# A change to a kernel

A Trainium2 kernel in raw Bass. Each change is traced through the code before it is run; then its result is given, and at the end why.

## The inputs

From the reference program:

~~~python
kernel_name = 'mk_macaron_d4_jaxref_r8_1ab274'
~~~

The reference program's inputs, by name, type and shape:

~~~text
L0_attn_x: float32 [1, 2048, 128]
L0_attn_w_qkv: float32 [128, 384]
L0_attn_w_out: float32 [128, 128]
L0_attn_pos_bias: float32 [44, 16]
L0_attn_scale_embed: float32 [44, 8]
L0_attn_if_gain: float32 [16]
L0_ffn_w_gate: float32 [352, 128]
L0_ffn_w_up: float32 [352, 128]
L0_ffn_w_down: float32 [128, 352]
L1_attn_wq: float32 [128, 128]
L1_attn_bq: float32 [128]
L1_attn_wk: float32 [128, 128]
L1_attn_bk: float32 [128]
L1_attn_wv: float32 [128, 128]
L1_attn_bv: float32 [128]
L1_attn_wo: float32 [128, 128]
L1_attn_bo: float32 [128]
L1_ffn_wqkv: float32 [2, 128, 1536]
L1_ffn_q_scale: float32 [2, 64]
L1_ffn_k_scale: float32 [2, 64]
L1_ffn_wo: float32 [2, 512, 128]
L1_ffn_ln_g: float32 [2, 128]
L1_ffn_ln_b: float32 [2, 128]
L1_ffn_w1: float32 [2, 128, 682]
L1_ffn_b1: float32 [2, 682]
L1_ffn_w2: float32 [2, 341, 128]
L1_ffn_b2: float32 [2, 128]
L2_attn_Wq: float32 [128, 128]
L2_attn_bq: float32 [128]
L2_attn_Wk: float32 [128, 128]
L2_attn_bk: float32 [128]
L2_attn_Wv: float32 [128, 128]
L2_attn_bv: float32 [128]
L2_attn_Wo: float32 [128, 128]
L2_attn_bo: float32 [128]
L2_ffn_w_router: float32 [8, 128]
L2_ffn_w1: float32 [128, 2048]
L2_ffn_w2: float32 [2048, 128]
L3_attn_Wq: float32 [128, 128]
L3_attn_bq: float32 [128]
L3_attn_Wk: float32 [128, 128]
L3_attn_bk: float32 [128]
L3_attn_Wv: float32 [128, 128]
L3_attn_bv: float32 [128]
L3_attn_Wp: float32 [128, 128]
L3_attn_bp: float32 [128]
L3_attn_rel_bias_table: float32 [32, 16]
L3_ffn_Wr: float32 [128, 8]
L3_ffn_br: float32 [8]
L3_ffn_W1: float32 [8, 128, 512]
L3_ffn_b1: float32 [8, 512]
L3_ffn_W2: float32 [8, 512, 128]
L3_ffn_b2: float32 [8, 128]
~~~

## The kernel

This version passes the check below. Parts that the changes do not touch are left out, as marked.

~~~python
from contextlib import ExitStack
import numpy as np
import concourse.bass as bass
from concourse import mybir
ALU = mybir.AluOpType
ACT = mybir.ActivationFunctionType
AXX = mybir.AxisListType.X
F32 = mybir.dt.float32
BF16 = mybir.dt.bfloat16
I32 = mybir.dt.int32
N = 2048
NT = 16
OFFS = list(range(41)) + [128, 48, 192]
NJ = len(OFFS)
PAD = 192
NEG = -1.0e30
# ... lines 17 to 19 left out
def const_arrays():
    f = np.float32
    c = {}
    ident = np.eye(128, dtype=f)
# ... lines 24 to 29 left out
    c["c_mats"] = np.concatenate([ident, ident[::-1], shift, carry, blk, blk8], axis=1)
# ... lines 31 to 40 left out
    first = np.where((np.arange(128)[:, None] < 64) & (j < 64), f(NEG), band).astype(f)
    c["c_band"] = np.concatenate([band, first], axis=1)
# ... lines 43 to 61 left out
    copy = np.arange(128) // 8 % 4
    c["c_rep"] = np.stack([copy == 0, -1.0 * (copy >= 2), -1.0 * (copy % 2 == 1), copy > 0], 1).astype(f)
# ... lines 64 to 78 left out
class Queue:
    def __init__(self, sem):
        self.sem, self.count, self.items, self.waited = sem, 0, [], {}
    def wait(self, *tokens):
        for t in tokens:
            if not t:
                continue
            if isinstance(t, list):
                self.wait(*t)
            elif self.waited.get(t[0].num, 0) < t[1]:
                self.waited[t[0].num] = t[1]
                self.items.append(lambda e, t=t: e.wait_ge(t[0], t[1]))
    def do(self, fn, *tokens):
        self.wait(*tokens)
# ... lines 93 to 99 left out
    def ts(self, o, a, s1, s2, op0, op1, *w):
        if op1 is None:
            return self.do(lambda e: e.tensor_scalar(o, a, s1, None, op0), *w)
        return self.do(lambda e: e.tensor_scalar(o, a, s1, s2, op0, op1), *w)
# ... lines 104 to 107 left out
    def copy(self, o, a, *w):
        return self.do(lambda e: e.tensor_copy(o, a), *w)
# ... lines 110 to 121 left out
    def tr(self, parts, ident, *w):
        def fn(e):
            for o, a in parts:
                k = a.shape[0]
                last = e.transpose(o, a, ident[0:k, 0:k])
            return last
        return self.do(fn, *w)
class DmaSem:
    def __init__(self, sem):
        self.sem, self.count = sem, 0
    def load(self, q, o, a, *w):
        q.wait(*w)
        self.count += 16
        q.items.append(lambda e: e.dma_start(o, a).then_inc(self.sem, 16))
        return (self.sem, self.count)
# ... lines 137 to 139 left out
    def f32(self, *shape, parts=128):
        n = int(np.prod(shape))
        a = self.t[0:parts, self.at:self.at + n]
        self.at += n + (n & 1)
        assert self.at <= self.size, ("arena", self.at, self.size)
        return shaped(a, shape)
# ... lines 146 to 164 left out
def build(nc, I, out, scr):
    ctx = ExitStack()
    with ctx:
        def sb(name, n):
            return ctx.enter_context(nc.sbuf_tensor(name, [128, n], F32))
        def sem(name):
            return ctx.enter_context(nc.semaphore(name))
        g = Prog()
        g.I, g.scr = I, scr
        g.X = shaped(sb("X", 2048)[:, :], (NT, 128))
        g.XN = shaped(sb("XN", 2048)[:, :], (NT, 128))
        g.XT = sb("XT", 2052)
        g.C = sb("C", 128 * 4 + 16 + 128)
        g.identb = ctx.enter_context(nc.sbuf_tensor("identb", [128, 128], BF16))
        g.st = shaped(sb("st", 96)[:, :], (NT, 6))
# ... lines 180 to 187 left out
        g.free = [None] * 8
        g.early = {}
        g.near_bias = None
        V, A, G, P, S = (Queue(sem(n)) for n in ("s_dve", "s_act", "s_pool", "s_pe", "s_sp"))
        g.V, g.A, g.G, g.P, g.S = V, A, G, P, S
        g.l0_ready = False
        g.d_x, g.d_c, g.d_w, g.d_out, g.d_scr, g.d_w2 = (
            DmaSem(sem(n)) for n in ("d_x", "d_c", "d_w", "d_out", "d_scr", "d_w2"))
        g.d_st = [DmaSem(sem("d_st%d" % i)) for i in range(2)]
        g.d_ms = [DmaSem(sem("d_ms%d" % i)) for i in range(4)]
        g.d_ps = [DmaSem(sem("d_ps%d" % i)) for i in range(4)]
        g.d_h, g.d_r, g.d_b = (DmaSem(sem(n)) for n in ("d_h", "d_r", "d_b"))
        g.t_x = g.d_x.load(S, g.X, I["L0_attn_x"])
        g.t_c = g.d_c.load(S, g.C[:, :], I["c_mats"])
        g.ident, g.anti, g.shift, g.carry = (g.C[:, 128 * i:128 * i + 128] for i in range(4))
# ... lines 203 to 210 stand in the diff
            g.ar.at = 0
            stage(g)
            barrier(g)
        t = g.d_out.load(S, out, g.X, g.V.now(), g.A.now(), g.G.now())
        S.wait(t, *[(d.sem, d.count) for d in [g.d_scr] + g.d_ps])
        block = ctx.enter_context(nc.Block())
        @block.vector
        def _(e):
            for f in V.items:
                f(e)
        @block.scalar
        def _(e):
            for f in A.items:
                f(e)
        @block.gpsimd
# ... lines 226 to 237 left out
def barrier(g):
    tokens = [q.now() for q in (g.V, g.A, g.G, g.P)]
    for q in (g.V, g.A, g.G, g.P, g.S):
        q.wait(*tokens)
    g.free = [None] * 8
def statistics(g, src, c, *w):
    V, G = g.V, g.G
    ts = [V.do(lambda e, k=k: e.bn_stats(g.st[:, 4 * c + k, :], src[k]), *w) for k in range(4)]
    for k in range(4):
        t = V.do(lambda e, k=k: e.bn_aggr(g.mv[:, 4 * c + k, :], g.st[:, 4 * c + k, :]), ts[k])
    cols = slice(4 * c, 4 * c + 4)
    t = V.ts(g.rs[:, cols], g.mv[:, cols, 1], 1e-5, None, ALU.add, None, t)
    return G.tt(g.rs[:, cols], g.rs[:, cols], g.half[:, cols], ALU.pow, t, g.t_half)
def center(g, src, dst, c, t):
    return [g.V.ts(dst[k], src[k], g.mv[:, 4 * c + k, 0:1], g.rs[:, 4 * c + k:4 * c + k + 1], ALU.subtract, ALU.mult, t)
            for k in range(4)]
def settled(g, c, *w):
    g.early[c] = statistics(g, [g.X[:, 4 * c + k, :] for k in range(4)], c, *w)
def normalize(g, src, dst, *w):
    def four(a, c):
        return [a[:, 4 * c + k, :] for k in range(4)]
    out = []
    early, g.early = g.early, {}
    def stat(c):
        return early[c] if c in early else statistics(g, four(src, c), c, *w)
    t = stat(0)
    for c in range(1, 5):
        n = stat(c) if c < 4 else None
        out += center(g, four(src, c - 1), four(dst, c - 1), c - 1, t)
        t = n
    return out
def turn(g, src, dst, ready, scale=None, bias=None, shifted=False, banks=(0, 1)):
    A, V, P = g.A, g.V, g.P
    out = []
    for c in range(4):
        b = banks[c % len(banks)]
        t = P.tr([(g.bank[b][:, 128 * k:128 * k + 128], src[:, 4 * c + k, :]) for k in range(4)],
                 g.ident, g.free[b], ready[4 * c:4 * c + 4])
        cols = slice(512 * c, 512 * c + 512)
        if shifted:
            a = A.act(dst[0:64, cols], g.bank[b][0:64, :], ACT.Copy, t)
            v = V.copy(dst[64:128, 512 * c + 1:512 * c + 513], g.bank[b][64:128, :], t)
            g.free[b] = [a, v]
            out.append([a, v])
        elif scale is not None:
            g.free[b] = A.act(dst[:, cols], g.bank[b], ACT.Identity, t, scale=scale, bias=bias)
            out.append(g.free[b])
        else:
            g.free[b] = A.act(dst[:, cols], g.bank[b], ACT.Copy, t)
            out.append(g.free[b])
    return out
def quant(g, dst, src, ng, m, *w):
    V, G = g.V, g.G
    a, b, c, s, r = m
    sh = [128, ng, 16]
    ai = c.bitcast(I32)
    t = V.red(s, src, ALU.max, *w, mag=True)
    t1 = V.ts(r, s, (1.0 / 6.0) * (1.0 + 2.0 ** -22), 1e-12, ALU.mult, ALU.max, t)
    ts = V.ts(s, s, 1.0 / 6.0, 1e-12, ALU.mult, ALU.max, t)
    t = V.recip(r, r, t1)
    t = V.tt(a, src, bc(r, sh, 2), ALU.mult, t)
    t2 = V.stt(b, a, SPLIT, a, ALU.mult, ALU.subtract, t)
    t3 = g.A.act(c, a, ACT.Abs, t)
    t3 = V.ts(ai, c, 1.0, None, ALU.is_lt, None, t3)
    t2 = V.stt(b, a, SPLIT, b, ALU.mult, ALU.subtract, t2)
    t4 = V.ts(a, a, MAGIC, -MAGIC, ALU.add, ALU.add, t2, t3)
    t = V.do(lambda e: e.copy_predicated(b, ai, a), t4)
    return V.tt(dst, b, bc(s, sh, 2), ALU.mult, t, ts)
# ... lines 306 to 311 stand in the diff
        g.wgu = g.wr.f32(704)
        g.wdt = g.wr.f32(3, 128)
# ... lines 314 to 319 stand in the diff
                t = g.d_w.load(S, wq[0:r, 3 * k + m, :], g.I[name][128 * m:128 * m + r, :], tz)
        t = g.d_w.load(S, W[:, 768:1120], g.I["L0_ffn_w_down"])
        m = (ar.f32(70, 16), ar.f32(70, 16), ar.f32(70, 16), ar.f32(70), ar.f32(70))
        w3 = W.rearrange("p (a b) -> p a b", b=16)
        t = quant(g, w3, w3, 70, m, t)
        for k in range(2):
            tp = P.tr([(g.bank[k][:, 128 * m:128 * m + min(128, 352 - 128 * m)], wq[0:min(128, 352 - 128 * m), 3 * k + m, :])
                       for m in range(3)], g.ident, t)
            A.act(g.wgu[:, 352 * k:352 * k + 352], g.bank[k][:, 0:352], ACT.Copy, tp)
        tp = P.tr([(g.bank[2][0:min(128, 352 - 128 * m), 128 * m:128 * m + 128],
                    W[:, 768 + 128 * m:768 + min(352, 128 * m + 128)]) for m in range(3)], g.ident)
        A.act(g.wdt[:, 0:2, :], g.bank[2][:, 0:256].rearrange("p (a b) -> p a b", a=2), ACT.Copy, tp)
        t = A.act(g.wdt[0:96, 2, :], g.bank[2][0:96, 256:384], ACT.Copy, tp)
        g.free[0:3] = [t] * 3
    H = ar.f32(2, 4, 352)
# ... lines 335 to 341 stand in the diff
        mm = [z[:, 0:32] for z in m[0]]
        t = quant(g, x4, x4, 32, mm, tn[4 * c:4 * c + 4], V.now())
        tx += [t] * 4
    tT = turn(g, g.XN, g.XT, tx)
    hfree = [None, None]
    sgfree = [None, None]
    tfree = [None, None]
    th, tq, ty = {}, {}, {}
    def up(c):
        for k in range(4):
            i = 4 * c + k
            b = 2 + 2 * (i % 2)
            lt = g.XT[:, 128 * i:128 * i + 128]
            tg = P.mm([(g.bank[b][:, 0:352], lt, g.wgu[:, 0:352], True, True)], g.free[b], tT[c])
            tu = P.mm([(g.bank[b + 1][:, 0:352], lt, g.wgu[:, 352:704], True, True)], g.free[b + 1])
            g.free[b] = A.act(SG[:, i % 2, :], g.bank[b][:, 0:352], ACT.Silu, tg, sgfree[i % 2])
# ... lines 358 to 360 left out
        th[c] = t
    def round_h(c):
        h3 = H[:, c % 2, :, :].rearrange("p a (b k) -> p (a b) k", k=16)
        tq[c] = quant(g, h3, h3, 88, m[0], th[c], V.now())
    def down(c):
        for m3 in range(3):
            r = min(128, 352 - 128 * m3)
            b = 6 + m3 % 2
            t = P.tr([(g.bank[b][0:r, 128 * k:128 * k + 128], H[:, c % 2, k, 128 * m3:128 * m3 + r]) for k in range(4)],
                     g.ident, tq[c], g.free[b])
# ... lines 371 to 381 left out
    def add(c):
        t = ty[c]
        xs = g.X[:, 4 * c:4 * c + 4, :].rearrange("p a b -> p (a b)")
        g.free[c % 2] = V.stt(xs, g.bank[c % 2], 0.5, xs, ALU.mult, ALU.add, t)
        settled(g, c, g.free[c % 2])
# ... lines 387 to 393 left out
def l0_attn(g):
    V, A, G, P, S = g.V, g.A, g.G, g.P, g.S
    ar = g.ar
    I = g.I
# ... lines 398 to 404 left out
    W2 = ar.f32(NJ, 32)
# ... lines 406 to 411 left out
    PR = [PR[:, i, :] for i in range(7)] + [g.XN[:, 4 * i:4 * i + 4, :].rearrange("p a b -> p (a b)") for i in range(4)]
    PV = [PV[:, i, :] for i in range(8)] + [g.XT[:, 512 * i:512 * i + 512] for i in range(4)]
    S8 = ar.f32(6, 512)
    SM = ar.f32(4, NJ, 16)
    mx = ar.f32(4, 16)
    sm = ar.f32(4, 16)
    EP = ar.bf16(4, NJ, 3, 16)
    ET = ar.bf16(2, NJ // 2, 512, parts=96)
    YT = ar.f32(512)
    g.d_w.load(S, W[:, 0:384], I["L0_attn_w_qkv"])
    g.d_w.load(S, W[:, 384:512], I["L0_attn_w_out"])
    g.d_w.load(S, posb, I["h_posb"])
    g.d_w.load(S, se, I["h_se"])
    g.d_w.load(S, gain, I["h_gain"])
    g.d_w.load(S, lmask, I["c_lmask"])
    tw = g.d_w.load(S, sel32, I["c_sel"])
# ... lines 428 to 441 stand in the diff
            b = 2 + k
            t = P.mm([(g.bank[b], W[:, 128 * k:128 * k + 128], g.XT[:, 512 * c:512 * c + 512], True, True)],
                     g.free[b], tT[c], tw)
            d = dst[:, o + 512 * c:o + 512 * c + 512]
            g.free[b] = A.act(d, g.bank[b], ACT.Copy, t) if k != 2 else V.copy(d, g.bank[b], t)
        tq.append([g.free[2], g.free[3], g.free[4]])
    g.free[2] = g.free[3] = [g.free[2], g.free[3]]
    prf, pvf = [tq[3]] * 11, [tq[3]] * NPR
    s8f, etf = [None] * 6, [None] * 2
    ts8, tet, tx = ({} for _ in range(3))
    f = {"npr": 0, "sm": None, "ep": None, "yt": None}
    def score_steps(c):
        made = {}
        def product(j):
            s = f["npr"] % 11
# ... lines 457 to 461 left out
        def gather(j, first, last):
# ... lines 463 to 465 left out
            prf[s] = P.mm([(g.bank[b][p:p + 32, :], W2[:, j, :], PR[s], j % 2 == 0, j % 2 == 1)],
                          t, g.free[b] if first else None, tW)
# ... lines 468 to 472 left out
        for gr in range(6):
            x = [j for j in [8 * gr + x for x in (0, 2, 4, 6, 1, 3, 5, 7)] if j < NJ]
            js += [(j, i == 0, i == len(x) - 1) for i, j in enumerate(x)]
# ... lines 476 to 482 left out
    def soft_steps(c):
        flat = "p a b -> p (a b)"
        tkn = {}
        def lift(k):
# ... lines 487 to 489 left out
            t = P.tr(parts, g.ident, [ts8[c, gr] for gr in range(6)], g.free[2])
# ... lines 491 to 510 left out
        def drop(n):
            v = g.bank[4].bitcast(BF16)[0:96, 0:512]
            t = P.tr([(v[:, 128 * k:128 * k + 128], EP[:, k, 2 * n:2 * n + 2, :, :].rearrange("p a b c -> p (a b c)"))
                      for k in range(4)], g.identb, [tkn[k] for k in range(4)], g.free[4])
# ... lines 515 to 530 left out
    def value_steps(c):
# ... lines 532 to 549 left out
        def close():
# ... lines 551 to 554 left out
            f["yt"] = P.tr([(g.bank[4][:, 128 * k:128 * k + 128], YT[:, 128 * k:128 * k + 128]) for k in range(4)],
                           g.ident, t, g.free[4])
            xs = g.X[:, 4 * c:4 * c + 4, :].rearrange("p a b -> p (a b)")
# ... lines 558 to 571 left out
def weave(*lists):
    order = sorted((a + (b - a) * (i + 0.5) / len(x), k, i) for k, (x, a, b) in enumerate(lists) for i in range(len(x)))
    for _, k, i in order:
        lists[k][0][i]()
class Steps:
    LAG = 0.08
    def __init__(self, g, banks):
        self.g, self.banks = g, list(banks)
        self.all, self.by, self.token, self.bank = [], {}, {}, {}
        self.left = {b: [] for b in self.banks}
    def add(self, key, q, us, rank, emit, after, opens=0, closes=None, table=None):
        s = {"key": key, "q": q, "us": us, "rank": rank, "emit": emit, "after": [k for k in after if k is not None],
             "opens": opens, "closes": closes, "table": table}
        self.all.append(s)
        self.by[key] = s
    def order(self):
        todo = sorted(self.all, key=lambda s: s["rank"])
# ... lines 589 to 591 left out
        while todo:
            best = None
            for s in todo:
# ... lines 595 to 598 left out
                if s["opens"]:
# ... lines 600 to 605 left out
                if best is None or t < best[0] - 1e-9:
# ... lines 607 to 611 left out
            if s["q"] != "dma":
# ... lines 613 to 615 left out
            if s["opens"]:
                del idle[b]
                held[s["key"]] = [b, s["opens"], 0.0]
# ... lines 619 to 628 left out
    def emit(self):
        pending = {b: self.g.free[b] for b in self.banks}
        users = {}
        for _, s in self.order():
            w = [self.token[k] for k in s["after"]]
            if s["opens"]:
                self.bank[s["key"]] = s["bank"]
                w.append(pending[s["bank"]])
                users[s["key"]] = []
            self.token[s["key"]] = s["emit"](w)
            if s["closes"]:
                users[s["closes"]].append(self.token[s["key"]])
                pending[self.bank[s["closes"]]] = users[s["closes"]]
def l1_ffn(g):
    V, A, G, P, S = g.V, g.A, g.G, g.P, g.S
    ar = g.ar
    I = g.I
    tn = normalize(g, g.X, g.XN)
    band = ar.bf16(2, 128)
    b32 = ar.f32(2, 128)
    tband = V.copy(band, b32, g.d_b.load(S, b32, I["c_band"]))
    XF = g.XN
    wts = []
# ... lines 652 to 672 stand in the diff
    T2 = ar.f32(2, 1024)
    SQ = ar.f32(2, 1024)
    QT = ar.f32(2, 4, 128)
    VS = ar.f32(6, 512)
    VB = ar.f32(6, 512)
    rn = ar.f32(4, 16)
    nb = ar.f32(2, 8)
    rs = ar.f32(3, 8)
    PB = ar.f32(3, 8, 128)
    PT = ar.f32(2, 8, 128)
    OT = ar.f32(2, 4, 128)
    H2 = ar.f32(2, 4, 128)
    XC = ar.f32(4, 64)
    GS = ar.f32(3, 512)
    HT = ar.f32(2, 3, 512)
    XH = ar.f32(2, 512)
    vsem = g.d_ps + g.d_st
    tz = [V.fill(g.XT[64:128, 0:1], 0.0), G.fill(KTA[:, :, 0:64], 0.0),
          G.fill(VB[0:64, 0, :], 0.0)]
    sets = [(0, 1)]
    st = Steps(g, [b for b in range(8) if b not in sum(sets, ())])
    tok, bank = st.token, st.bank
# ... lines 695 to 703 stand in the diff
        w4 = [("in", 4 * c + k) for k in range(4)] if l == 0 else [("final", 0, c)]
        own, over = (slice(512 * c, 512 * c + 512), slice(512 * c + 1, 512 * c + 513))
        used = [] if l == 0 else [("proj", 0, i, j) for i in range(4 * c, min(16, 4 * c + 5)) for j in range(3)]
        rank = 100 * tile(l, 4 * c) - 250
        def trn(w):
            b = bank["turn", l, c]
            return P.tr([(g.bank[b][:, 128 * k:128 * k + 128], XF[:, 4 * c + k, :]) for k in range(4)], g.ident, w)
        st.add(("turn", l, c), "pe", 0.5, rank, trn, w4, opens=2)
        st.add(("own", l, c), "act", 0.6, rank,
               lambda w: A.act(g.XT[0:64, own], g.bank[bank["turn", l, c]][0:64, :], ACT.Copy, w),
               [("turn", l, c)] + used, closes=("turn", l, c))
        st.add(("over", l, c), "dve", 0.7, rank,
               lambda w: V.copy(g.XT[64:128, over], g.bank[bank["turn", l, c]][64:128, :], w),
               [("turn", l, c), "zero"] + used, closes=("turn", l, c))
    def tables(l, i):
        n = tile(l, i)
        s, rank = n % 4, 100 * n - 150
        prev = [] if n < 4 else [("rot",) + divmod(n - 4, 16) + (j,) for j in range(2)]
        st.add(("rq", l, i), "dma", 2.2, rank,
# ... lines 723 to 734 stand in the diff
        def before(k, key):
            return [(key,) + divmod(n - k, 16)] if n >= k else []
        def mm(j):
            def f(w):
                return P.mm([(g.bank[bank["proj", l, i, j]], x, wts[l]["WQ"][:, 512 * j:512 * j + 512], True, True)], w)
            st.add(("proj", l, i, j), "pe", 0.87, rank + j, f, need, opens=2 if j < 2 else 1)
        def square(j):
            st.add(("sq", l, i, j), "act", 0.6, rank + j,
                   lambda w: A.act(s2[:, 512 * j:512 * j + 512], g.bank[bank["proj", l, i, j]], ACT.Square, w),
                   [("proj", l, i, j)] + before(2, "norm"), closes=("proj", l, i, j))
        def rotate(j):
            def f(w):
                src = g.bank[bank["proj", l, i, j]].rearrange("p (h d) -> p h d", h=8)
                o1 = q3[:, 512 * j:512 * j + 512].rearrange("p (h d) -> p h d", h=8)
                o2 = t2[:, 512 * j:512 * j + 512].rearrange("p (h d) -> p h d", h=8)
# ... lines 750 to 752 left out
            st.add(("rot", l, i, j), "dve", 1.36, rank + 10 + j, f,
                   [("proj", l, i, j), ("sq", l, i, j), ("scaled", l, i)] + before(3, "turnq") + before(3, "turnk") +
                   ([("add",) + divmod(n - 2, 16) + (j,)] if n >= 2 else []), closes=("proj", l, i, j))
# ... lines 756 to 767 left out
        def power(w):
            t = G.tt(r, r, g.half[:, :], ALU.pow, w, g.t_half)
            return G.ts(r, r, 1e12, None, ALU.min, None, t)
# ... lines 771 to 775 left out
        st.add(("v", l, i), "act", 0.6, rank + 30,
               lambda w: A.act(VS[:, n % 6, :], g.bank[bank["proj", l, i, 2]], ACT.Copy, w),
               [("proj", l, i, 2)] + before(6, "values") + before(6, "low") + before(6, "high"), closes=("proj", l, i, 2))
        st.add(("high", l, i), "dma", 2.2, rank + 30,
               lambda w: vsem[n % 6].load(S, VB[64:128, n % 6, :], VS[0:64, n % 6, :], w),
               [("v", l, i)] + before(6, "values"))
        if i < 15:
            st.add(("low", l, i), "dma", 2.2, rank + 30,
                   lambda w: vsem[(n + 1) % 6].load(S, VB[0:64, (n + 1) % 6, :], VS[64:128, n % 6, :], w),
                   [("v", l, i), "zero"] + before(5, "values"))
        elif n < 31:
            st.add(("low", l, i), "none", 0.0, rank + 30, lambda w: w, [("v", l, i)])
    def turn_qk(l, i):
        n = tile(l, i)
        rank = 100 * n + 40
        def tr(key, o):
            def f(w):
                b = bank[key, l, i]
                return P.tr([(g.bank[b][:, 128 * k:128 * k + 128], QK[:, n % 3, o + 128 * k:o + 128 * k + 128])
                             for k in range(4)], g.ident, w)
            return f
        st.add(("turnq", l, i), "pe", 0.5, rank, tr("turnq", 0), [("add", l, i, 0)], opens=1)
# ... lines 798 to 800 left out
        st.add(("turnk", l, i), "pe", 0.5, rank, tr("turnk", 512), [("unit", l, i)], opens=1)
# ... lines 802 to 806 left out
    def attend(l, i):
# ... lines 808 to 810 left out
        def scores(w):
            parts = []
            for b in (b0, b1):
                parts.append((g.bank[b].rearrange("p (s k) -> p s k", s=4), g.identb[:, :],
# ... lines 815 to 823 left out
        st.add(("scores", l, i), "pe", 1.45, rank, scores,
               [("qt", l, i), ("kt", l, i), "band", "zero"] + ([("kt", l, i - 1)] if i else []) +
# ... lines 826 to 850 left out
        def turn_p(k):
            def f(w):
                b = bank["tp%d" % k, l, i]
                return P.tr([(g.bank[b][:, 128 * s:128 * s + 128], PB[:, n % 3, 4 * k + s, :]) for s in range(4)],
                            g.ident, w)
            st.add(("tp%d" % k, l, i), "pe", 0.5, rank + 6 + k, f, [("share", l, i)], opens=1)
# ... lines 857 to 861 left out
            else:
                st.add(("pt1", l, i), "dve", 0.69, rank + 7, lambda w: V.copy(o, g.bank[bank["tp1", l, i]], w),
# ... lines 864 to 867 left out
            b = bank["values", l, i]
            parts = []
            for a in range(4):
                for half in range(2):
                    for odd in range(2):
                        h = 2 * a + odd
                        v = (VB, VS)[half][:, n % 6, 64 * h:64 * h + 64]
                        o = g.bank[b][64 * odd:64 * odd + 64, 128 * a + 64 * half:128 * a + 64 * half + 64]
                        parts.append((o, v, PT[:, n % 2, 4 * odd + a, 64 * half:64 * half + 64], True, True))
            return P.mm(parts, w)
        st.add(("values", l, i), "pe", 1.6, rank + 8, values,
               [("pt0", l, i), ("pt1", l, i), ("v", l, i), ("high", l, i), "zero"] +
               ([("low", l, i - 1)] if i else []), opens=1)
        st.add(("ot", l, i), "act", 0.6, rank + 9,
               lambda w: A.act(OT[:, n % 2, :, :].rearrange("p a b -> p (a b)"), g.bank[bank["values", l, i]], ACT.Copy, w),
# ... lines 883 to 889 stand in the diff
    def feed(l, c):
        m = 4 * l + c
        rank = 100 * tile(l, 4 * c + 3) + 70
        own = XF[:, 4 * c:4 * c + 4, :]
        h2 = H2[:, m % 2, :, :]
        got = [("x", l, 4 * c + k) for k in range(4)]
        def before(k, key):
            return [(key,) + divmod(m - k, 4)] if m >= k else []
        st.add(("last", l, c), "pool", 0.25, rank, lambda w: G.copy(XC[:, c, :], XF[:, 4 * c + 3, 64:128], w),
               got + ([("shift", 0, c + 1)] if l and c < 3 else []))
        st.add(("half", l, c), "pool", 0.65, rank, lambda w: G.copy(h2[:, :, 0:64], own[:, :, 0:64], w),
               got + before(2, "th"))
        def shift(w):
            o = g.bank[bank["shift", l, c]][:, 0:256].rearrange("p (a b) -> p a b", b=64)
            parts = [(o, g.shift, own[:, :, 64:128], True, False),
                     (o[:, 1:4, :], g.carry, own[:, 0:3, 64:128], False, c == 0)]
# ... lines 906 to 908 left out
        st.add(("shift", l, c), "pe", 1.0, rank, shift, got + ([("last", l, c - 1)] if c else []), opens=1)
        st.add(("moved", l, c), "act", 0.4, rank,
               lambda w: A.act(h2[:, :, 64:128], g.bank[bank["shift", l, c]][:, 0:256].rearrange("p (a b) -> p a b", b=64),
                               ACT.Copy, w), [("shift", l, c)] + before(2, "th"), closes=("shift", l, c))
        st.add(("bias", l, c), "pool", 1.05, rank + 3,
               lambda w: G.tt(own, own, bc(wts[l]["B2"], [128, 4, 128], 1), ALU.add, w),
               [("shift", l, c), ("last", l, c), ("half", l, c), ("w", l)])
        cols = slice(4 * c, 4 * c + 4)
        def stats(w):
            ts = [V.do(lambda e, k=k: e.bn_stats(g.st[:, 4 * c + k, :], h2[:, k, :]), w) for k in range(4)]
            for k in range(4):
                t = V.do(lambda e, k=k: e.bn_aggr(g.mv[:, 4 * c + k, :], g.st[:, 4 * c + k, :]), ts[k])
            return V.ts(g.rs[:, cols], g.mv[:, cols, 1], 1e-5, None, ALU.add, None, t)
# ... lines 922 to 926 left out
        def th(w):
            b = bank["th", l, c]
            return P.tr([(g.bank[b][:, 128 * k:128 * k + 128], h2[:, k, :]) for k in range(4)], g.ident, w)
        st.add(("th", l, c), "pe", 0.5, rank + 3, th, [("center", l, c)], opens=1)
        rh = XH[:, m % 2, :]
        st.add(("xh", l, c), "act", 0.75, rank + 3,
               lambda w: A.act(rh, g.bank[bank["th", l, c]], ACT.Identity, w, scale=wts[l]["LG"][:, 0:1],
                               bias=wts[l]["LG"][:, 1:2]),
               [("th", l, c), ("w", l)] + (before(2, "up0") + before(2, "up1") + before(2, "up2")), closes=("th", l, c))
        def size(k):
            return min(128, 341 - 128 * k)
        def gate(k):
            def f(w):
                o = 341 + 128 * k
                return P.mm([(g.bank[bank["gate%d" % k, l, c]][0:size(k), :], wts[l]["W1"][:, o:o + size(k)], rh,
                              True, True)], w)
            st.add(("gate%d" % k, l, c), "pe", 0.87, rank + 4, f, [("xh", l, c)], opens=1)
        def gelu(k):
            r = size(k)
            st.add(("gelu%d" % k, l, c), "act", 0.65, rank + 4,
                   lambda w: A.act(GS[0:r, k, :], g.bank[bank["gate%d" % k, l, c]][0:r, :], ACT.Gelu, w,
                                   bias=wts[l]["B1"][0:r, 3 + k:4 + k]),
                   [("gate%d" % x, l, c) for x in range(3)] + before(1, "mul%d" % k), closes=("gate%d" % k, l, c),
                   table="gelu")
        def up(k):
            r = size(k)
            def f(w):
                return P.mm([(g.bank[bank["up%d" % k, l, c]][0:r, :], wts[l]["W1"][:, 128 * k:128 * k + r], rh,
                              True, True)], w)
            st.add(("up%d" % k, l, c), "pe", 0.87, rank + 5, f, [("xh", l, c)], opens=1)
            st.add(("mul%d" % k, l, c), "dve", 0.69, rank + 5,
                   lambda w: V.stt(HT[0:r, m % 2, k, :], g.bank[bank["up%d" % k, l, c]][0:r, :],
                                   wts[l]["B1"][0:r, k:k + 1], GS[0:r, k, :], ALU.add, ALU.mult, w),
# ... lines 960 to 966 left out
        def down(w):
            parts = []
            for k in range(4):
                for x in range(3):
                    parts.append((g.bank[bank["down", l, c]][:, 128 * k:128 * k + 128],
                                  HT[0:size(x), m % 2, x, 128 * k:128 * k + 128], wts[l]["W2"][0:size(x), x, :],
                                  x == 0, x == 2))
            return P.mm(parts, w)
        st.add(("down", l, c), "pe", 2.7, rank + 6, down, [("mul%d" % k, l, c) for k in range(3)], opens=1)
        xs = own.rearrange("p a b -> p (a b)")
# ... lines 977 to 979 left out
        if l == 1:
            def join(w):
                x4 = g.X[:, 4 * c:4 * c + 4, :]
                t = V.stt(x4, own, 0.5, x4, ALU.mult, ALU.add, w)
# ... lines 984 to 995 left out
    for k in given:
        st.add(k, "none", 0.0, -1000, lambda w, k=k: tok[k], [])
    st.emit()
def attn8(g, pre, names, scale, causal):
    V, A, G, P, S = g.V, g.A, g.G, g.P, g.S
    ar = g.ar
    I = g.I
# ... lines 1003 to 1007 left out
    def load_rotation(c):
        cols = slice(512 * c, 512 * c + 512)
        trot.append((g.d_r, g.d_h, g.d_b, g.d_scr)[c].load(S, ROT[:, :, cols], I["c_rot8"][:, :, cols]))
# ... lines 1011 to 1014 left out
    for k in range(len(names)):
        g.d_w.load(S, W[:, k, :], I[pre + names[k]])
    g.d_w.load(S, bqk, I[pre + "bqk"])
    g.d_w.load(S, MK, I["c_rep"])
    tw = g.d_w.load(S, bvb, I[pre + "bvo"])
# ... lines 1020 to 1031 left out
    AO = g.XN
# ... lines 1033 to 1049 left out
    for gr in range(4):
        one = g.ident[:, 32 * gr:32 * gr + 32].rearrange("p (h d) -> p h d", h=4)
        trep = G.copy(REP[:, gr, :].rearrange("p (h n d) -> p h n d", h=4, n=4), bc(one, [128, 4, 4, 8], 2))
    tov = [G.fill(VV[:, :, :, 8:9], 1.0), G.fill(VF[:, NT * 144:NT * 144 + 24], 0.0)]
    tn = normalize(g, g.X, g.XN)
    tT = turn(g, g.XN, g.XT, tn)
    trc = {}
    def compact(c, k):
        b, b2 = 2 * k, 2 * k + 1
        cols = slice(512 * c, 512 * c + 512)
        t = P.mm([(g.bank[b], W[:, k, :], g.XT[:, cols], True, True)], g.free[b], tT[c], tw)
# ... lines 1061 to 1063 left out
        t2 = P.mm([(g.bank[b2], W[:, 4 + k, :], g.XT[:, cols], True, True)], g.free[b2])
# ... lines 1065 to 1074 left out
    def spread(gr, c, k, b):
# ... lines 1076 to 1081 left out
        if k:
            tqk = G.ts(QK[:, 1, s, cols], RAW[:, x, :], MK[:, 0:1], MK[:, 3:4], ALU.mult, ALU.add, traw, tw, skf[s])
        else:
            tqk = G.ts(QK[:, 0, s, cols], RAW[:, x, :], MK[:, 0:1], None, ALU.mult, None, traw, tw, skf[s])
# ... lines 1086 to 1092 left out
    def project_v(i):
        b = spare()
        t = P.mm([(g.bank[b][:, 0:128], g.XT[:, 128 * i:128 * i + 128], W[:, 2, :], True, True)], g.free[b], tT[i // 4])
# ... lines 1096 to 1107 left out
    def need(table, key):
# ... lines 1109 to 1128 left out
    def max_pair(n, half, st, kc):
# ... lines 1130 to 1133 left out
        need(tsp, (gr, qc, 0))
        need(tsp, (gr, kc, 1))
# ... lines 1136 to 1145 left out
    def max_reduce(units):
        for n, h, st, kc, w, b, bias, t in units:
            o = MX[:, n % 2, h, st, kc:kc + 1]
            if bias is None:
# ... lines 1150 to 1158 left out
    def max_rows(n):
        gr, qc = stages[n]
        q, s, b = n % 2, gr % slots, spare()
        mnf[q] = P.tr([(g.bank[b][:, 128 * i:128 * i + 128], MN[:, q, i, :]) for i in range(4)], g.ident, tmx[n], g.free[b])
# ... lines 1163 to 1205 left out
    def value_step(n, kt):
        gr, lo = stages[n][0], low(n, kt)
        x = 2 * kt % 4
        need(tvv, kt)
# ... lines 1210 to 1219 left out
    def finish(n):
        gr, qc = stages[n]
        q, b = n % 2, spare()
        t = P.tr([(g.bank[b][:, 128 * k:128 * k + 128], OT[:, q, 128 * k:128 * k + 128]) for k in range(4)],
                 g.ident, tot[n], g.free[b])
# ... lines 1225 to 1240 left out
    for n, st, kc in units:
# ... lines 1242 to 1244 left out
    MARGIN = 3.0
    rate = min(1.0, full[15] / begin[15]) if causal else 1.0
    lead = max(full[n] - rate * begin[n] for n in range(16)) + MARGIN
    def target(p):
        need = [(begin[n] - MARGIN, full[n]) for n in range(16)]
        x = full[15]
        for (p0, f0), (p1, f1) in zip(need, need[1:]):
# ... lines 1252 to 1270 left out
    def step_products(n, kt, goal):
# ... lines 1272 to 1274 left out
        need(tsp, (stages[n][0], kt // 4, 1))
# ... lines 1276 to 1327 left out
    for j, (n, kt) in enumerate(steps):
# ... lines 1329 to 1351 left out
    tb = G.tt(g.X, g.X, bc(bvb[:, 1, :], [128, NT, 128], 1), ALU.add, tw, tn)
    tT = turn(g, AO, g.XT, tao)
    for c in range(4):
        b = 2 + c % 2
        t = P.mm([(g.bank[b][:, 128 * k:128 * k + 128], g.XT[:, 512 * c + 128 * k:512 * c + 128 * k + 128], W[:, 3, :],
                   True, True) for k in range(4)], tT[c], g.free[b])
        xs = g.X[:, 4 * c:4 * c + 4, :].rearrange("p a b -> p (a b)")
        g.free[b] = V.tt(xs, g.bank[b], xs, ALU.add, t, tb)
        settled(g, c, g.free[b])
def l1_attn(g):
    attn8(g, "L1a_", ("wq", "wk", "wv", "wo"), 0.25, False)
def l3_attn(g):
    attn8(g, "L3a_", ("wq", "wk", "wv", "wo", "wqr", "wkr"), 8.0 ** -0.5, True)
def l2_attn(g):
    V, A, G, P, S = g.V, g.A, g.G, g.P, g.S
    ar = g.ar
    I = g.I
# ... lines 1369 to 1372 left out
    for k, n in enumerate(("wq", "wk", "wv", "wo")):
        g.d_w.load(S, W[:, k, :], I["L2a_" + n])
    g.d_w.load(S, bq, I["L2a_bq"])
    g.d_w.load(S, bb, I["L2a_bb"])
    tw = g.d_w.load(S, sc, I["c_sc"])
# ... lines 1378 to 1384 left out
    tn = normalize(g, g.X, g.XN)
    tT = turn(g, g.XN, g.XT, tn)
    to = G.fill(VO[:, :, 128:130], 1.0)
    tq = []
    for c in range(4):
        b = 2 + c % 2
        t = P.mm([(g.bank[b], W[:, 0, :], g.XT[:, 512 * c:512 * c + 512], True, True)], tT[c], g.free[b], tw)
# ... lines 1392 to 1395 left out
    for i in range(NT):
        b = 4 + i % 2
        t = P.mm([(g.bank[b][:, 0:256], g.XT[:, 128 * i:128 * i + 128],
                   W[:, 1:3, :].rearrange("p a b -> p (a b)"), True, True)], g.free[b], tT[i // 4])
# ... lines 1400 to 1402 left out
        for k in range(2):
            t = V.ts(KS[:, i, k, :], KV[:, i % 2, 0:128], 0.0, sc[:, i, k:k + 1], ALU.max, ALU.mult, t1)
        kvf[i % 2] = t
        tk += [t, t2]
    for k in range(2):
# ... lines 1408 to 1410 left out
        g.free[6 + k] = tr4 = V.ts(R4[:, k, 128:144], g.blk, g.bank[6 + k][:, 128:129], None, ALU.mult, None)
    tf = [None, None]
    tao = []
    for i in range(NT):
# ... lines 1415 to 1418 left out
        t = V.ts(T1[:, q, :], g.bank[b][:, 0:144], sc[:, i, 0:1], None, ALU.mult, None, t, tf[q])
        t = V.stt(T3[:, q, :], g.bank[b][:, 144:288], sc[:, i, 1:2], T1[:, q, :], ALU.mult, ALU.add, t)
        g.free[b] = t
        t = V.ts(T3[:, q, 128:144], T3[:, q, 128:144], 1e-4, None, ALU.max, None, t)
        t = V.recip(T3[:, q, 128:144], T3[:, q, 128:144], t)
        t = V.tt(g.XN[:, i, :].rearrange("p (h d) -> p h d", h=16), T3[:, q, 0:128].rearrange("p (h d) -> p h d", h=16),
                 bc(T3[:, q, 128:144], [128, 16, 8], 2), ALU.mult, t, tT)
        tf[q] = t
        tao.append(t)
    tb = G.tt(g.X, g.X, bc(bb[:, 2, :], [128, NT, 128], 1), ALU.add, tn, tw)
    g.P.wait(tk)
    tT = turn(g, g.XN, g.XT, tao)
    for c in range(4):
        b = 4 + c % 2
        t = P.mm([(g.bank[b][:, 128 * k:128 * k + 128], g.XT[:, 512 * c + 128 * k:512 * c + 128 * k + 128], W[:, 3, :],
                   True, True) for k in range(4)], tT[c], g.free[b])
        xs = g.X[:, 4 * c:4 * c + 4, :].rearrange("p a b -> p (a b)")
        g.free[b] = V.tt(xs, g.bank[b], xs, ALU.add, t, tb)
        settled(g, c, g.free[b])
def near_bias(g):
    V, A, G, P, S = g.V, g.A, g.G, g.P, g.S
# ... lines 1440 to 1450 left out
    g.d_b.load(S, hot, g.I["c_hot"])
    g.d_b.load(S, neg, g.I["c_neg"])
    t = g.d_b.load(S, tab, g.I["L3_attn_rel_bias_table"])
    made = []
    def rest():
# ... lines 1456 to 1460 left out
        tn = g.d_scr.load(S, g.scr["bias"], neg, t0, t1)
        S.wait(tn)
        src = g.scr["bias"]
        def load_bias(v, t):
            for h in range(16):
                ap = bass.AP(src.tensor, src.offset + h * 768 + v * 384, [[1, 128], [1, 256]])
                tl = g.d_h.load(S, HB[:, h, :], ap, t)
            return tl
        tl = load_bias(0, None)
        made.append(G.copy(antib, g.anti))
        made.append(G.fill(BN[:, :, 0:384], 0.0))
        made.append(G.copy(HR, HB, tl))
        tl = G.copy(HP[:, 0], HB, load_bias(1, made[2]))
        tl = G.tt(HB, HB, HP[:, 0], ALU.subtract, tl)
        tl = G.copy(HP[:, 1], HB, tl)
# ... lines 1476 to 1488 left out
def moe(g, nf, top2):
    V, A, G, P, S = g.V, g.A, g.G, g.P, g.S
    ar = g.ar
    I = g.I
    pre = "L2f_" if top2 else "L3f_"
    W1 = ar.f32(8, nf * 128)
    W2 = ar.f32(8, nf, 128)
# ... lines 1496 to 1498 left out
    g.d_w.load(S, WR, I[pre + "wr"])
    g.d_w.load(S, BR, I[pre + "br"]) if not top2 else None
    tw = g.d_w.load(S, LT, I["c_lt"])
    if not top2:
        B1 = ar.f32(8, nf)
        B2 = ar.f32(128, parts=8)
        GT = ar.f32(2048, parts=8)
        g.d_w.load(S, B1, I[pre + "b1"])
        tw = g.d_w.load(S, B2, I[pre + "b2"])
    tex = []
    for e in range(8):
        d = (g.d_ms + g.d_ps)[e]
        d.load(S, W1[:, e, :], I[pre + "w1"][:, e, :])
        tex.append(d.load(S, W2[:, e, :, :], I[pre + "w2"][:, e, :, :]))
    bias_steps = [] if top2 or g.near_bias else near_bias(g)
# ... lines 1514 to 1519 left out
    tn = normalize(g, g.X, g.XN)
    hf, nup, txs = {}, [0], [None] * NT
    def ups(e, c, *w):
        th = []
        for m1 in range(nf):
            b = nup[0] % 4
            nup[0] += 1
            t = P.mm([(g.bank[b], W1[:, e, 128 * m1:128 * m1 + 128], g.XT[:, 512 * c:512 * c + 512], True, True)],
                     g.free[b], tex[e], *w)
            o = HT[:, m1, 512 * c:512 * c + 512]
            if top2:
                t = A.act(o, g.bank[b], ACT.Gelu, t, hf.get((m1, c)))
            elif m1 % 2 or e == 0:
                t = A.act(o, g.bank[b], ACT.Relu, t, hf.get((m1, c)), tw, bias=B1[:, e, m1:m1 + 1])
            else:
                t = V.ts(o, g.bank[b], B1[:, e, m1:m1 + 1], 0.0, ALU.add, ALU.max, t, hf.get((m1, c)))
            g.free[b] = t
            th.append(t)
        return e, c, th
    def turn_in(c):
        b = 4 + c % 2
        t = P.tr([(g.bank[b][:, 128 * k:128 * k + 128], g.XN[:, 4 * c + k, :]) for k in range(4)],
                 g.ident, g.free[b], tn[4 * c:4 * c + 4])
        g.free[b] = A.act(g.XT[:, 512 * c:512 * c + 512], g.bank[b], ACT.Copy, t)
        return g.free[b]
    def logits():
# ... lines 1546 to 1552 stand in the diff
    if top2:
        t = V.copy(L, lg, t)
    else:
        t = V.tt(L, lg, bc(BR, [128, NT, 8], 1), ALU.add, t, tw)
    g.free[6] = t
    s8, s88 = [128, NT, 8], [128, NT, 8, 8]
    t = V.red(m, L, ALU.max, t)
    t = V.tt(L, L, bc(m, s8, 2), ALU.subtract, t)
    t = A.act(L, L, ACT.Exp, t)
# ... lines 1562 to 1569 stand in the diff
    last = t
    for i in range(NT):
        t = V.tt(be[:, i], pj[:, i], pe[:, i], ALU.is_gt, last)
        t2 = V.tt(tm[:, i], pj[:, i], pe[:, i], ALU.is_equal)
    t = V.tt(TM, TM, bc(LT[:, 0, :, :].rearrange("p a b -> p (a b)"), [128, NT, 64], 1), ALU.mult, t2, tw)
    t = V.tt(BE, BE, TM, ALU.add, t)
    tr = V.red(L2.rearrange("p i e -> p (i e)"), BE.rearrange("p i (e j) -> p (i e) j", e=8), ALU.add, t)
    if top2:
        t = V.stt(L2, L2, 1.5, L, ALU.is_lt, ALU.mult, tr)
        t = V.red(m, L2, ALU.add, t)
        t = V.recip(m, m, t)
        t = V.ts(m, m, 0.5, None, ALU.mult, None, t)
        tg = V.tt(L2, L2, bc(m, s8, 2), ALU.mult, t)
    else:
        t = V.tt(BE, BE, bc(LT[:, 1, :, :].rearrange("p a b -> p (a b)"), [128, NT, 64], 1), ALU.add, tr)
        for i in range(NT):
            t2 = V.tt(tm[:, i], be[:, i], pj[:, i], ALU.mult, t)
        t2 = V.red(BE[:, :, 0:8], TM.rearrange("p i (e j) -> p i e j", e=8), ALU.add, t2, t)
        t3 = V.ts(BE[:, :, 8:16], L2, 0.5, None, ALU.is_lt, None, t)
        t = V.ts(BE[:, :, 0:8], BE[:, :, 0:8], 0.8, None, ALU.is_lt, None, t2)
        t = V.tt(BE[:, :, 0:8], BE[:, :, 0:8], BE[:, :, 8:16], ALU.max, t, t3)
        t = V.tt(L2, BE[:, :, 0:8], L, ALU.mult, t)
        tg = V.ts(L2, L2, 0.5, None, ALU.mult, None, t)
    if bias_steps:
        bias_steps[0]()
    def gate_bias(c):
        b = 4 + c % 2
        t = P.tr([(g.bank[b][0:8, 128 * k:128 * k + 128], L2[:, 4 * c + k, :]) for k in range(4)], g.ident, tg, g.free[b])
        t = g.free[b] = A.act(GT[:, 512 * c:512 * c + 512], g.bank[b][0:8, :], ACT.Copy, t)
        return c, t
    def gate_add(c, t):
        b = 6 + c % 2
        t = P.mm([(g.bank[b][:, 128 * k:128 * k + 128], GT[:, 512 * c + 128 * k:512 * c + 128 * k + 128], B2,
                   True, True) for k in range(4)], t, tw, g.free[b])
        xs = g.X[:, 4 * c:4 * c + 4, :].rearrange("p a b -> p (a b)")
        g.free[b] = V.tt(xs, g.bank[b], xs, ALU.add, t, txs[4 * c:4 * c + 4])
        txs[4 * c:4 * c + 4] = [g.free[b]] * 4
    todo, gates = [first], []
    for e in range(8):
        for c in range(4):
            if e or c:
                todo.append(ups(e, c))
            if len(todo) > 1:
                moe_down(g, todo.pop(0), HT, W2, L2, nf, hf, tg, txs)
            if bias_steps and 3 <= e < 7:
                bias_steps[1](4 * e + c - 12, 4 + (4 * e + c + 2) % 4)
            if e == 2 and not top2:
                gates.append(gate_bias(c))
            if e == 3 and not top2:
                gate_add(*gates.pop(0))
    moe_down(g, todo.pop(0), HT, W2, L2, nf, hf, tg, txs)
def moe_down(g, what, HT, W2, L2, nf, hf, tg, txs):
    e, c, th = what
    b = 4 + (4 * e + c) % 4
    parts = []
    for k in range(4):
        for m1 in range(nf):
            parts.append((g.bank[b][:, 128 * k:128 * k + 128], HT[:, m1, 512 * c + 128 * k:512 * c + 128 * k + 128],
                          W2[:, e, m1, :], m1 == 0, m1 == nf - 1))
    t = g.P.mm(parts, th, g.free[b])
    for m1 in range(nf):
        hf[(m1, c)] = t
    for k in range(4):
        i = 4 * c + k
        txs[i] = g.V.stt(g.X[:, i, :], g.bank[b][:, 128 * k:128 * k + 128], L2[:, i, e:e + 1], g.X[:, i, :],
# ... lines 1635 to 1642 left out
def lay_out(x):
# ... lines 1644 to 1647 left out
    for k in ("L0_attn_w_qkv", "L0_attn_w_out", "L0_ffn_w_gate", "L0_ffn_w_up", "L0_ffn_w_down",
              "L1_ffn_wqkv", "L1_ffn_wo", "L1_ffn_w1", "L1_ffn_w2", "L3_attn_rel_bias_table"):
# ... lines 1650 to 1660 left out
    o["h_b2"] = np.ascontiguousarray(np.broadcast_to(a["L1_ffn_b2"][:, None, :], (2, 128, 128)))
    qs, ks = a["L1_ffn_q_scale"], a["L1_ffn_k_scale"]
    sw = lambda v: np.concatenate([v[:, 32:], v[:, :32]], 1)
    o["h_qs"] = np.ascontiguousarray(np.broadcast_to(
        np.stack([qs, sw(qs), ks, sw(ks)], 1)[:, None], (2, 128, 4, 64)))
    half8 = (np.arange(128) // 8) * 8 + (np.arange(128) + 4) % 8
    for pre, src, names, tr in (("L1a_", "L1_attn_", ("wq", "wk", "wv", "wo"), True),
                                ("L3a_", "L3_attn_", ("Wq", "Wk", "Wv", "Wp"), False),
                                ("L2a_", "L2_attn_", ("Wq", "Wk", "Wv", "Wo"), True)):
        for d, n in zip(("wq", "wk", "wv", "wo"), names):
            w = a[src + n]
            o[pre + d] = np.ascontiguousarray(w.T) if tr else w
            if src == "L3_attn_" and d in ("wq", "wk"):
# ... lines 1674 to 1695 left out
def program(nc, arrays):
    named, I = {}, {}
    for name, v in arrays.items():
        named["in_" + name] = v
        I[name] = nc.dram_tensor("in_" + name, v.shape, mybir.dt.from_np(v.dtype), kind="ExternalInput").ap()
    out = nc.dram_tensor("out_0", (128, NT, 128), F32, kind="ExternalOutput").ap()
    scr = {"parts": nc.dram_tensor("scr_parts", (2, 3, 128, 2048), BF16, kind="Internal").ap(),
           "bias": nc.dram_tensor("scr_bias", (16, 768), F32, kind="Internal").ap()}
# ... lines 1704 to 1713 left out
~~~

## The check

Each version is built for the chip and then run in the instruction-level simulator with its race detector on. The run must end, and the outputs must be finite and agree with the reference within bounds. A version can fail by a data race, a semaphore race, a deadlock, NaN or inf, wrong values, a read of memory that it has not written, or a refusal by the build. The simulator fills memory that was never written with NaN and refuses most reads of bytes that still belong to an earlier tile.

## Change 1, to the kernel above

~~~diff
--- before.py
+++ after.py
@@ -203,8 +203,7 @@
         g.blk = g.C[:, 512:528]
         g.blk8 = g.C[:, 528:656]
         g.t_half = V.fill(g.half[:, :], -0.5)
-        V.copy(g.identb[:, :], g.ident, g.t_c)
-        barrier(g)
+        P.wait(g.t_c)
         stages = [l0_ffn, l0_attn, l0_ffn, l1_ffn, l1_attn, l1_ffn,
                   l2_ffn, l2_attn, l2_ffn, l3_ffn, l3_attn, l3_ffn]
         for stage in stages:
@@ -306,6 +305,7 @@
 def l0_ffn(g):
     V, A, G, P, S = g.V, g.A, g.G, g.P, g.S
     ar = g.ar
+    tn = None
     if not g.l0_ready:
         g.l0_ready = True
         g.wr.at = 0
@@ -314,6 +314,8 @@
         W = ar.f32(1120)
         wq = W[:, 0:768].rearrange("p (a b) -> p a b", a=6)
         tz = V.fill(W[:, 0:768], 0.0)
+        tn = normalize(g, g.X, g.XN, g.t_x)
+        V.copy(g.identb[:, :], g.ident, g.t_c)
         for k, name in ((0, "L0_ffn_w_gate"), (1, "L0_ffn_w_up")):
             for m in range(3):
                 r = min(128, 352 - 128 * m)
@@ -335,7 +337,8 @@
     SG = ar.f32(2, 352)
     HT = ar.f32(2, 3, 512)
     m = [(ar.f32(88, 16), ar.f32(88, 16), ar.f32(88, 16), ar.f32(88), ar.f32(88)) for _ in range(1)]
-    tn = normalize(g, g.X, g.XN, g.t_x)
+    if tn is None:
+        tn = normalize(g, g.X, g.XN)
     tx = []
     for c in range(4):
         x4 = g.XN[:, 4 * c:4 * c + 4, :].rearrange("p a (b k) -> p (a b) k", k=16)
@@ -428,14 +431,14 @@
     tz = G.fill(W2, 0.0)
     tk = G.fill(KT[:, 0:PAD], 0.0)
     tv = G.fill(VT[:, 0:PAD], 0.0)
+    tn = normalize(g, g.X, g.XN)
+    tT = turn(g, g.XN, g.XT, tn)
     t = V.ts(se, se, 1.0, 8.0 ** -0.5, ALU.add, ALU.mult, tw)
     tsel = V.copy(sel.rearrange("p a b -> p (a b)"), sel32)
     tW = []
     for k in range(2):
         tW.append(V.tt(W2[:, k:NJ:2, 16 * k:16 * k + 16], bc(g.blk, [128, NJ // 2, 16], 1),
                        bc(se[:, k:NJ:2], [128, NJ // 2, 16], 2), ALU.mult, t, tz))
-    tn = normalize(g, g.X, g.XN)
-    tT = turn(g, g.XN, g.XT, tn)
     tq = []
     for c in range(4):
         for k, dst, o in ((0, QT, 0), (1, KT, PAD), (2, VT, PAD)):
@@ -652,21 +655,23 @@
     g.wr.at = 0
     for l in range(2):
         m = g.wr if l == 0 else ar
-        w = dict(WQ=m.f32(1536), WO=m.f32(4, 128), W1=m.f32(682), W2=m.f32(3, 128), B1=m.f32(6), LG=m.f32(2),
-                 B2=m.f32(128), QS=m.f32(4, 64))
-        d = g.d_w if l else g.d_w2
-        d.load(S, w["WQ"], I["L1_ffn_wqkv"][l])
-        th = g.d_h.load(S, w["QS"], I["h_qs"][l])
+        wts.append(dict(WQ=m.f32(1536), WO=m.f32(4, 128), W1=m.f32(682), W2=m.f32(3, 128), B1=m.f32(6), LG=m.f32(2),
+                        B2=m.f32(128), QS=m.f32(4, 64)))
+    for l, w in enumerate(wts):
+        tqs = g.d_h.load(S, w["QS"], I["h_qs"][l])
+    twq = g.d_b.load(S, wts[0]["WQ"], I["L1_ffn_wqkv"][0])
+    tqs = [V.ts(w["QS"][:, 0:2, :], w["QS"][:, 0:2, :], 8.0, None, ALU.mult, None, tqs) for w in wts][-1]
+    def load_weights(l):
+        w, d = wts[l], g.d_w if l else g.d_w2
+        if l:
+            d.load(S, w["WQ"], I["L1_ffn_wqkv"][l])
         d.load(S, w["WO"], I["L1_ffn_wo"][l].rearrange("(a p) n -> p a n", p=128))
         d.load(S, w["W1"], I["L1_ffn_w1"][l])
         d.load(S, w["W2"][:, 0:2, :], I["L1_ffn_w2"][l][0:256, :].rearrange("(a p) n -> p a n", p=128))
         d.load(S, w["W2"][0:85, 2, :], I["L1_ffn_w2"][l][256:341, :])
         d.load(S, w["B1"], I["h_b1"][l])
         d.load(S, w["LG"], I["h_ln"][l])
-        w["all"] = d.load(S, w["B2"], I["h_b2"][l])
-        wts.append(w)
-    for w in wts:
-        w["qs"] = V.ts(w["QS"][:, 0:2, :], w["QS"][:, 0:2, :], 8.0, None, ALU.mult, None, th)
+        return d.load(S, w["B2"], I["h_b2"][l])
     KTA = ar.f32(4, 64 + 2048)
     RQ = ar.f32(4, 256)
     QK = ar.f32(3, 1024)
@@ -695,9 +700,11 @@
     tok["zero"], tok["band"] = tz, tband
     for k in range(NT):
         tok["in", k] = tn[k]
-    for l in range(2):
-        tok["w", l] = [wts[l]["all"], wts[l]["qs"]]
+    tok["wq", 0], tok["qs"] = twq, tqs
     given = list(tok)
+    st.add(("w", 0), "dma", 6.0, -130, lambda w: load_weights(0), [])
+    st.add(("w", 1), "dma", 8.0, 300, lambda w: load_weights(1), [("proj", 0, 3, 2)])
+    st.add(("wq", 1), "none", 0.0, 300, lambda w: w, [("w", 1)])
     def tile(l, i):
         return 16 * l + i
     def chunk_in(l, c):
@@ -723,12 +730,12 @@
                lambda w: g.d_ms[s].load(S, RQ[:, s, :], I["c_rot"][:, 256 * i:256 * i + 256], w), prev)
         r4 = RQ[:, s, :].rearrange("p (a b) -> p a b", a=4)
         st.add(("scaled", l, i), "pool", 0.65, rank, lambda w: G.tt(r4, r4, wts[l]["QS"], ALU.mult, w),
-               [("rq", l, i), ("w", l)])
+               [("rq", l, i), "qs"])
     def project(l, i):
         n = tile(l, i)
         x = g.XT[:, 128 * i:128 * i + 128]
         chunks = sorted({i // 4, max(0, 128 * i - 1) // 512})
-        need = [(k, l, c) for c in chunks for k in ("own", "over")] + [("w", l), "zero"]
+        need = [(k, l, c) for c in chunks for k in ("own", "over")] + [("wq", l), "zero"]
         rank = 100 * n
         r4 = RQ[:, n % 4, :].rearrange("p (a b) -> p a b", a=4)
         q3, t2, s2 = QK[:, n % 3, :], T2[:, n % 2, :], SQ[:, n % 2, :]
@@ -883,7 +890,7 @@
                [("values", l, i)] + ([("out",) + divmod(n - 2, 16)] if n >= 2 else []), closes=("values", l, i))
         st.add(("out", l, i), "pe", 0.95, rank + 9,
                lambda w: P.mm([(g.bank[bank["out", l, i]][:, 0:128], OT[:, n % 2, k, :], wts[l]["WO"][:, k, :],
-                                k == 0, k == 3) for k in range(4)], w), [("ot", l, i)], opens=1)
+                                k == 0, k == 3) for k in range(4)], w), [("ot", l, i), ("w", l)], opens=1)
         st.add(("x", l, i), "dve", 0.27, rank + 10,
                lambda w: V.tt(XF[:, i, :], g.bank[bank["out", l, i]][:, 0:128], XF[:, i, :], ALU.add, w),
                [("out", l, i), ("turn", l, i // 4)], closes=("out", l, i))
@@ -1546,7 +1553,7 @@
         return P.mm([(g.bank[6][:, 8 * i:8 * i + 8], g.XT[:, 128 * i:128 * i + 128], WR, True, True) for i in range(NT)],
                     tT, tw, g.free[6])
     tT = [turn_in(0), turn_in(1)]
-    first = None if top2 else ups(0, 0, tT[0])
+    first = ups(0, 0, tT[0])
     tT += [turn_in(2), turn_in(3)]
     t = logits()
     lg = g.bank[6][:, 0:128].rearrange("p (i e) -> p i e", e=8)
@@ -1562,8 +1569,6 @@
     t = V.red(m, L, ALU.add, t)
     t = V.recip(m, m, t)
     t = V.tt(L, L, bc(m, s8, 2), ALU.mult, t)
-    if top2:
-        first = ups(0, 0)
     be = BE.rearrange("p i (e j) -> p i e j", e=8)
     tm = TM.rearrange("p i (e j) -> p i e j", e=8)
     pe, pj = bc(L, s88, 3), bc(L, s88, 2)
~~~

### Trace

1. Hunks in order.
 - `build`: the `identb` copy and the opening `barrier(g)` go, and `P.wait(g.t_c)` comes in (semaphore d_c).
 - `l0_ffn`: `normalize` (X, XN, st/mv/rs) and the `identb` copy move ahead of the first weight loads. The later normalize runs only if `tn is None`.
 - `l0_attn`: normalize and turn (XN, XT, banks 0 and 1) move ahead of the `se`, `sel`, `W2` work.
 - `l1_ffn` weights: allocations stay. QS loads go on d_h, WQ of l=0 moves to d_b, and the rest goes into `load_weights` on d_w2/d_w.
 - Tokens: `("wq",0)`, `"qs"`, and steps `("w",0)`, `("w",1)`, `("wq",1)`. `scaled`, `proj` and `out` change their needs.
 - `moe`: `first = ups(0, 0, tT[0])` for both variants (banks 0 to 3, HT), with the later top2 call removed.

2. Barrier removal. Which engine now reads something without its wait?
 - `g.half` is filled by V. G reads it in `statistics` with `t, g.t_half` as tokens, so that closes.
 - `g.ident` is read by P in `P.tr`, after `P.wait(g.t_c)` at the head of the P queue.
 - X is read by V `bn_stats` with `*w` = t_x. `center` follows on V, which has already waited.
 - `identb` is written by V with t_c as a token. Its printed readers (`drop`, `scores`) are in later stages, behind the stage-end `barrier(g)`.
 - G's read of `g.ident` in `attn8` is also behind a barrier whose V token follows V's wait on t_c.
 - The `W` fill gives tz, the wq loads wait on tz on S, and `quant` waits on the last d_w count. The removed barrier took nothing else from the printed lines.

3. `l0_ffn` order. Does the moved normalize lose an edge for `quant` of x4? It gives V a wait on G's power token, and G waits only on V, so no P edge ever came from it. `quant(g, x4, ..., tn[4*c:4*c+4], V.now())` still names the tokens. On the second call `l0_ready` is true, `tn` is None, and normalize runs after a barrier with no need of t_x. Closed.

4. `l0_attn`. G formerly inherited V's wait on tw through the statistics tokens, since `se` preceded them. Can G or A now read loaded constants too early? `P.mm` of the projections names tw, and the evacuations wait on P. `prf, pvf = [tq[3]] * ...` seeds the product slots with tokens behind that. `tW` still names `t, tz`, and `tsel` is still issued after V's tw wait. The users of `tsel`, posb and lmask are in lines left out. No printed line shows a lost edge.

5. `l1_ffn` QS. Two loads go on d_h, adding 32. `tqs` is the second token, and both `V.ts` wait on the full count. `[-1]` is the later V token, so it covers both. `scaled` needs `"qs"`, which closes it.

6. `l1_ffn` WQ on d_b. Lines as the queues receive them:
 - `tband = V.copy(band, b32, g.d_b.load(S, b32, I["c_band"]))`
 - `twq = g.d_b.load(S, wts[0]["WQ"], I["L1_ffn_wqkv"][0])`

 Let B be d_b's count at entry. The first load returns (d_b, B+16), and V's copy waits for d_b >= B+16. The second returns (d_b, B+32).
 The S items are: b32 load, QS 0 load, QS 1 load, WQ load. Between the b32 and WQ loads, does S wait on V or on d_b? `load` calls `q.wait(*w)`, and all three later calls pass no `w`. So S issues all four without a stop.

7. Can V's wait at B+16 be met by the other DMA? The Trainium skill's DMA page says that a DMA's 16 increments come from engines finishing independently (the sequencer writes those of unused engines at once). It says that two DMAs in flight on one semaphore let the later one's early completions fill the earlier one's count. It adds that a semaphore per in-flight slot is needed.
 Example: nine engines finish b32 while seven have finished both b32 and WQ. Further skew, say 12 b32 increments plus 4 from WQ, reaches B+16 with four engines' share of b32 still missing. V would then copy stale `b32` into `band`.

8. Does something else hold WQ back? V reaches the band copy only after `normalize`, which delays the wait but not the WQ issue, so it widens the overlap. Could `waited` skip the wait because V already saw a larger d_b count? `waited` stores counts, and B+16 is new on V, so the wait is emitted. P's wait for `twq` at B+32 is the full total and is sound; only V's intermediate one is exposed.

9. Check against sharing elsewhere in the printed code. `tw` in `l0_attn` is the last of seven d_w loads, a full total. `attn8` gives each rotation chunk its own semaphore. `load_bias(1, made[2])` waits until the first batch has been consumed. In `values`, `("high", l, i)` is listed before `("low", l, i - 1)`, so with high issued later the larger count is waited on and the smaller skipped. In the old code d_b had one load in this stage. So the new pair is a pattern those printed lines do not contain.

10. Remaining `l1_ffn` steps. `load_weights` returns the last count of d_w2 or d_w, which is full. `("w",1)` waits on `("proj",0,3,2)`, a P step that needs nothing of it, so S does not cycle. `out`, `xh`, `bias` name `("w", l)`. `gelu`, `up` and `down` follow `xh`. `("wq",1)` follows `("w",1)`, which includes WQ. Closed.

11. `moe`. For top2, `ups(0,0,tT[0])` reads XT chunk 0 after its evacuation and names `tex[0]`. Banks 0 to 3 are apart from turn_in's 4 and 5 and from the logits' bank 6. `todo=[first]` still feeds `moe_down` once. HT's placement is in lines left out.

12. Forecast. The d_b pair is the finding: V waits at B+16 while S has already been free to issue the second incrementer. It is present on every schedule, since no S wait lies between the loads. A possible stale read of `b32` is its consequence, and a semaphore check should name the shared wait first. The other hunks close on the printed lines.

Verdict before the run: it fails with a semaphore race (chance of passing: 7 in 100).

### Result

The version failed with a semaphore race.

~~~text
SemaphoreRace: DVE (I-1718) waits for semaphore $123 d_b >= 16, which can be met by SP (I-35991) (incremented it to 16) and also by SP (I-35994) (incremented it to 32): on hardware the wait may pass after either.
~~~

## Trying a fix

Steps 6 to 8 found this. The first load is `b32` and the second `wts[0]["WQ"]`; DVE waits for $123 `d_b` >= 16, and SP's two increments reach 16 and 32. WQ needs a semaphore without pending intermediate waits; `d_x` is idle here and its printed wait lies behind barriers.

~~~diff
--- before.py
+++ after.py
@@ -660,5 +660,5 @@
     for l, w in enumerate(wts):
         tqs = g.d_h.load(S, w["QS"], I["h_qs"][l])
-    twq = g.d_b.load(S, wts[0]["WQ"], I["L1_ffn_wqkv"][0])
+    twq = g.d_x.load(S, wts[0]["WQ"], I["L1_ffn_wqkv"][0])
     tqs = [V.ts(w["QS"][:, 0:2, :], w["QS"][:, 0:2, :], 8.0, None, ALU.mult, None, tqs) for w in wts][-1]
     def load_weights(l):
~~~

The copy's `d_b` wait now has only the `b32` load in flight. On `d_x`, the printed counts become 32 and, on the second `l1_ffn` call, 48; stage barriers order each increment after the earlier wait. PE still waits for the returned token before `proj`. The two QS loads share `d_h`, but only their full total is waited on. Remaining risk is a left-out use of `d_x`, or a fault in another hunk, such as HT placement in `moe`, that this race hid. Chance of passing: 80 in 100.

The patched version passed the check.

The run confirms that moving the `WQ` load to `d_x` removes the reported race, and no fault hidden behind it shows in the simulator; the patched version was not run on a chip. The patch cures the fault and gives up no part of the change and no overlap. `d_w` may be another place, but it was not run: its next printed load, in `load_weights(1)`, is emitted after `("proj", 0, 3, 2)` but passes no wait to S, so the ordering would rest on other waits in S's queue. The other hunks passed together, and none was tested alone.

## Why change 1 failed

The deciding rule comes from the Trainium skill's DMA page: a DMA's 16 increments come from engines that finish independently, and DMAs in flight together on one semaphore can fill each other's counts. So a wait below the full total is safe only if the waiting engine already knows a count that meets it, or the next DMA on that semaphore is ordered after that wait, or after the increments that the wait counts. Before the change `WQ` was loaded on `d_w2`, whose total alone was waited on, and `d_b` carried one load in this stage. A chip can be harmed too: that page reports stale partitions from this sharing in one trn2 test program. That harm in this kernel is not run.

The trace in hindsight. Step 6 and the rule and second example of step 7 decided it and hold: four S items without a stop, and an intermediate wait that the second load's increments can help fill. The first example of step 7 shows no harm: nine engines done with `b32` and seven done with both loads make all 16 shares of `b32` landed, at a count of B+23. Step 8 is off where it says that `normalize` widens the overlap: a later wait on V does not change how the two DMAs overlap, and it gives `b32` more time to land. Step 10 is off where it says that `("w", 1)` waits on `("proj", 0, 3, 2)`: `lambda w: load_weights(1)` drops `w`, so that need sets only the place in the emission order and puts no wait on S. None of these three changes the verdict. Step 4 is off on one point, without effect on the verdict: as far as the printed lines show, `settled` in `l0_ffn` has already issued the statistics, so `normalize` in `l0_attn` takes them from `g.early`, queues nothing on G, and never passed V's wait on `tw` to G. The patched version passes with only the semaphore changed, so the hunks that steps 2 to 5, 10 and 11 weigh raise no fault in this check when taken together, the removed barrier and the early `ups` included. Steps 4 and 11 left some lines open (users of `tsel`, placement of `HT`); the pass shows no fault there in the simulator.

To carry over. When a load is moved to another semaphore, list every wait on that semaphore and check that the new DMA cannot start before each earlier, smaller count has either been waited for or been reached by the increments that the wait counts. A wait on the full total is sound; an intermediate one is sound only if the waiting engine already knows a count that meets it, or the next DMA on that semaphore is ordered after that wait or after the increments that it counts.
